# A change to a kernel

A Trainium2 kernel in raw Bass. Each change is traced through the code before it is run; then its result is given, and at the end why.

## The inputs

The reference program's inputs, by name, type and shape:

~~~text
x: float32 [3125, 128]
src: int32 [50000]
dst: int32 [50000]
edge_type_8: int32 [50000]
node_type_8: int32 [3125]
L0_gnn_Wk: float32 [2, 8, 128, 128]
L0_gnn_Wq: float32 [2, 8, 128, 128]
L0_gnn_Wv: float32 [2, 8, 128, 128]
L0_gnn_Wa: float32 [2, 8, 128, 128]
L0_gnn_pri: float32 [2, 8, 8]
L0_gnn_Watt: float32 [2, 8, 8, 16, 16]
L0_gnn_Wmsg: float32 [2, 8, 8, 16, 16]
L0_gnn_skip: float32 [2, 8]
L0_gnn_ln_g: float32 [2, 128]
L0_gnn_ln_b: float32 [2, 128]
L0_gnn_Wff: float32 [128, 128]
L0_gnn_bff: float32 [128]
L1_gnn_W_self: float32 [128, 128]
L1_gnn_b_self: float32 [128]
L1_gnn_W_neigh: float32 [128, 128]
L1_gnn_b_neigh: float32 [128]
L2_gnn_lin_w: float32 [128, 128]
L2_gnn_lin_b: float32 [128]
L2_gnn_weight: float32 [3, 128, 128]
L2_gnn_w_ih: float32 [384, 128]
L2_gnn_w_hh: float32 [384, 128]
L2_gnn_b_ih: float32 [384]
L2_gnn_b_hh: float32 [384]
L3_gnn_W1: float32 [128, 256]
L3_gnn_att_src1: float32 [4, 64]
L3_gnn_att_dst1: float32 [4, 64]
L3_gnn_b1: float32 [256]
L3_gnn_W2: float32 [256, 128]
L3_gnn_att_src2: float32 [1, 128]
L3_gnn_att_dst2: float32 [1, 128]
L3_gnn_b2: float32 [128]
~~~

## The kernel

This version passes the check below. Parts that the changes do not touch are left out, as marked.

~~~python
from contextlib import ExitStack, contextmanager
import numpy as np
import concourse.bass as bass
from concourse import mybir
F32 = mybir.dt.float32
F16 = mybir.dt.float16
BF16 = mybir.dt.bfloat16
I32 = mybir.dt.int32
ALU = mybir.AluOpType
ACT = mybir.ActivationFunctionType
AX = mybir.AxisListType
ds = bass.ds
P = 128
D = 128
BIG = 3.0e38
LN_EPS = 1e-05
class Chain:
    def __init__(self, eng, sem, done=0):
        self.eng, self.sem, self.done, self.offset = eng, sem, done, 0
    def link(self, ins):
        ins.then_inc(self.sem, 1)
        self.done += 1
        self.eng.wait_ge(self.sem, self.offset + self.done)
    def enter(self, i, steps):
        self.offset, self.first, self.steps = i * steps, self.done, steps
    def leave(self, rounds):
        assert self.done - self.first == self.steps, (self.done - self.first, self.steps)
        self.offset, self.done = 0, self.first + rounds * self.steps
def flat(ap):
    return ap.rearrange("p a b -> p (a b)")
def over_last(ap, n):
    return ap.unsqueeze(2).to_broadcast([ap.shape[0], ap.shape[1], n])
def over_mid(ap, n):
    return ap.unsqueeze(1).to_broadcast([ap.shape[0], n, ap.shape[1]])
# ... lines 35 to 37 left out
def signal(nc, name):
    num = turn.pop(0)
    handle = nc.alloc_semaphore(name=name, num=num)
    yield handle
    nc.gpsimd.sem_clear(handle)
    nc.release_semaphore(handle)
    turn.append(num)
def free(eng, *sems, by=1):
    for sem in sems:
        eng.sem_inc(sem, by)
class Shapes:
    def __init__(self, nodes, edges):
        self.N, self.E = nodes, edges
        self.NT = -(-nodes // P)
        self.NP = self.NT * P
# ... lines 53 to 55 left out
        self.T = -(-most // 32) * 32
        assert self.NT == 25 and self.EP == 125 and self.T == 416
class Edges:
    def __init__(self, sb, nc, s, name, detailed):
# ... lines 60 to 65 stand in the diff
            self.cut = sb(f"{name}_cut", [P, s.T], F32)
            self.gather = nc.dram_tensor(f"{name}_gather", [P, s.T * P], BF16, kind="Internal").ap()
            self.scatter = nc.dram_tensor(f"{name}_scatter", [P, s.T * P], BF16, kind="Internal").ap()
def constants(nc, k):
    with nc.Block() as block:
        @block.gpsimd
        def _(pool):
            pool.iota(k.iota[:, :], [[1, P]], base=0, channel_multiplier=0,
                      allow_small_or_imprecise_dtypes=True).then_inc(k.s_iota, 1)
            pool.iota(k.iota16[:, :], [[1, k.s.T]], base=0, channel_multiplier=0,
                      allow_small_or_imprecise_dtypes=True).then_inc(k.s_iota, 1)
            pool.iota(k.iota_p[:, :], [[0, 1]], base=0, channel_multiplier=1,
                      allow_small_or_imprecise_dtypes=True).then_inc(k.s_iota, 1)
            pool.iota(k.ident[:, :], [[1, P]], base=0, channel_multiplier=-1,
                      allow_small_or_imprecise_dtypes=True).then_inc(k.s_iota, 1)
        @block.vector
        def _(dve):
            chain = Chain(dve, k.s_const)
            dve.wait_ge(k.s_iota, 4)
            chain.link(dve.tensor_scalar(k.upto[:, :], k.ident[:, :], 0.0, -1.0, ALU.is_le, ALU.mult))
            chain.link(dve.tensor_scalar(k.ident[:, :], k.ident[:, :], 0.0, None, ALU.is_equal))
            chain.link(dve.memset(k.ones16[:, :], 1.0))
            chain.link(dve.memset(k.zeros16[:, :], 0.0))
            chain.link(dve.memset(k.ones[:, :], 1.0))
def bucket_edges(nc, k, order, key_d, node_d, type_d, name, refine):
    s = k.s
    T, NT, EP, ET = s.T, s.NT, s.EP, s.ET
    CH = 500
    NCH = NT * ET // CH
    half = NCH // 4
    TC = T // 104
    assert CH * NCH == NT * ET and NCH % 4 == 0
    with ExitStack() as ctx:
        def sb(n, shape, dt):
            return ctx.enter_context(nc.sbuf_tensor(f"{name}_{n}", shape, dt))
        def sem(n):
            return ctx.enter_context(signal(nc, f"{name}_{n}"))
        key = sb("key", [EP, ET], I32)
        node = sb("node_in", [EP, ET], I32)
# ... lines 105 to 108 left out
        U = sb("U", [EP, ET], F32)
        W = sb("W", [EP, ET], F32)
# ... lines 111 to 113 left out
        outer = ExitStack()
        with outer:
            def sbo(n, shape, dt):
                return outer.enter_context(nc.sbuf_tensor(f"{name}_{n}", shape, dt))
            onehot = sbo("onehot", [EP, NT, ET], F16)
            total = sbo("total", [EP, NT, ET], F32)
# ... lines 120 to 129 left out
            s_in = sem("s_in")
            s_hot = sem("s_hot")
            s_mm = sem("s_mm")
            s_ev = sem("s_ev")
            s_tiles = sem("s_tiles")
            s_out = sem("s_out")
            s_dve = sem("s_dve")
# ... lines 137 to 139 left out
            with nc.Block() as block:
                @block.sync
                def _(sp):
                    sp.dma_start(key[:, :], key_d.rearrange("(p t) -> p t", p=EP)).then_inc(s_in, 16)
                    sp.dma_start(node[:, :], node_d.rearrange("(p t) -> p t", p=EP)).then_inc(s_in, 16)
                    if type_d is not None:
                        sp.dma_start(typ[:, :], type_d.rearrange("(p t) -> p t", p=EP)).then_inc(s_in, 16)
# ... lines 147 to 150 left out
                def _(dve):
                    c = Chain(dve, s_dve)
                    dve.wait_ge(s_in, 48 if type_d is not None else 32)
                    c.link(dve.tensor_scalar(work[:, :], key[:, :], 7, None, ALU.arith_shift_right))
                    c.link(dve.tensor_copy(bucket[:, :], work[:, :]))
                    dve.tensor_tensor(onehot[:, :, :], over_mid(bucket[:, :], NT),
                                      over_last(k.iota16[0:EP, 0:NT], ET), ALU.is_equal).then_inc(s_hot, 1)
# ... lines 158 to 166 left out
                    c.link(dve.tensor_scalar(tix[:, :], k.iota_p[0:EP, :].to_broadcast([EP, TC]), float(TC), None, ALU.mult))
                    c.link(dve.tensor_tensor(tix[:, :], tix[:, :], k.iota[0:EP, 0:TC], ALU.add))
                    dve.wait_ge(s_ev, NCH + 4)
                    c.link(dve.tensor_reduce(count[:, :], total[:, :, :], AX.X, ALU.add))
                    c.link(dve.tensor_scalar(count[:, :], count[:, :], 127.0, None, ALU.add))
                    c.link(dve.tensor_copy(counti[:, :], count[:, :]))
                    c.link(dve.tensor_scalar(counti[:, :], counti[:, :], 7, None, ALU.arith_shift_right))
                    c.link(dve.tensor_copy(tiles[:, :], counti[:, :]))
# ... lines 175 to 180 stand in the diff
                    for b in range(NT):
                        last = dve.tensor_tensor_scan(total[:, b, :], total[:, b, :], total[:, b, :],
                                                      startc[:, b:b + 1], ALU.add, ALU.max)
# ... lines 184 to 186 left out
                    c.link(dve.tensor_tensor(bef_f, bef_f, hot_f, ALU.mult))
# ... lines 188 to 194 left out
                def _(pe):
                    pe.wait_ge(s_hot, 1)
# ... lines 197 to 206 left out
                def _(act):
                    free(act, s_ev, by=4)
                    for half_at in range(2):
                        dst = tot_f if half_at == 0 else bef_f
                        with act.Fori(0, half) as i:
                            for u in range(4):
                                act.wait_ge(s_mm, i * 4 + (half_at * NCH + u + 1))
                                act.activation(dst[:, ds(i * (4 * CH) + u * CH, CH)],
                                               k.psum[0:EP, 4 * half_at + u, 0:CH], ACT.Copy).then_inc(s_ev, 1)
        PER, SETS = 4, 4
# ... lines 217 to 219 left out
        s_oh = [sem(f"s_oh{h}") for h in range(SETS)]
        s_u = [sem(f"s_u{h}") for h in range(SETS)]
        s_w = [sem(f"s_w{h}") for h in range(SETS)]
        s_used = [sem(f"s_used{h}") for h in range(SETS)]
# ... lines 224 to 299 left out
def sort_tiles(nc, k, order):
    s = k.s
    T = s.T
    B = -(-T // P)
    width = [min(P, T - b * P) for b in range(B)]
    G = 8
    R = T // (2 * G)
    with ExitStack() as ctx:
        def sb(n, shape, dt):
            return ctx.enter_context(nc.sbuf_tensor(f"st_{n}", shape, dt))
        def sem(n):
            return ctx.enter_context(signal(nc, f"st_{n}"))
# ... lines 312 to 318 left out
        node = sb("node", [P, T], F16)
# ... lines 320 to 322 left out
        hot = sb("hot", [P, 2, G, P], F16)
        out = sb("out", [P, T, 2], F32)
        s_d, s_key = sem("s_d"), sem("s_key")
        s_bc, s_less, s_rank, s_hot, s_mv, s_out = (pair_of(n) for n in (
            "s_bc", "s_less", "s_rank", "s_hot", "s_mv", "s_out"))
# ... lines 328 to 337 left out
        with nc.Block() as block:
            @block.vector
            def _(dve):
                c = Chain(dve, s_d)
                U, W = k.pair[:, :, 0], k.pair[:, :, 1]
# ... lines 343 to 410 left out
            def _(act):
                free(act, *s_out)
                with act.Fori(0, R) as i:
                    for h in range(2):
                        act.wait_ge(s_mv[h], i + 2)
                        act.nop(nofuse=True)
                        act.activation(flat(out[:, ds(i * (2 * G) + h * G, G), :]), k.psum[:, 6 + h, 0:2 * G],
                                       ACT.Copy).then_inc(s_out[h], 1)
        G2 = 16
        R2 = T // (2 * G2)
        s_tr, s_rows, s_flags, s_back, s_d2 = (sem(n) for n in ("s_tr", "s_rows", "s_flags", "s_back", "s_d2"))
        s_wide, s_oh, s_w, s_ohs, s_ws = (pair_of(n) for n in ("s_wide", "s_oh", "s_w", "s_ohs", "s_ws"))
        rows = sb("rows", [P, B, P], F32)
        first = sb("first", [P, B, P], F32)
# ... lines 425 to 497 left out
        def sb(n, shape, dt):
            return ctx.enter_context(nc.sbuf_tensor(n, shape, dt))
        self.sb = sb
        self.iota = sb("iota", [P, P], F32)
        self.iota16 = sb("iota16", [P, s.T], F16)
        self.iota_p = sb("iota_p", [P, 1], F32)
        self.ident = sb("ident", [P, P], F32)
# ... lines 505 to 508 left out
        self.psum = ctx.enter_context(nc.psum_tensor("psum", [P, 8, 512], F32))
        self.s_got = [ctx.enter_context(nc.semaphore(f"s_got{q}")) for q in range(4)]
        self.got = 0
# ... lines 512 to 519 left out
            def _(pe):
                for c in range(chunks):
                    if c >= 8:
                        pe.wait_ge(s_taken[c % 2], (c - 8) // 2 + 1)
                    produce(pe, c, c % 8).then_inc(s_full, 1)
            @block.scalar
            def _(act):
                for c in range(0, chunks, 2):
                    act.wait_ge(s_full, c + 1)
                    take(lambda dst, src: act.activation(dst, src, ACT.Copy), c, c % 8).then_inc(s_taken[0], 1)
            @block.vector
            def _(dve):
                for c in range(1, chunks, 2):
                    dve.wait_ge(s_full, c + 1)
                    take(lambda dst, src: dve.tensor_copy(dst, src), c, c % 8).then_inc(s_taken[1], 1)
# ... lines 535 to 537 left out
    parts = chunked(k.s.NT, 4)
# ... lines 539 to 548 left out
    parts = chunked(k.s.NT, 4)
# ... lines 550 to 561 left out
    parts = chunked(k.s.NT, per)
# ... lines 563 to 573 left out
def typed_linear(nc, k, name, x_t, w_d, out, silu=False):
    s = k.s
    types = w_d.shape[0]
    parts = chunked(s.NP, 512)
# ... lines 578 to 584 left out
        acc = k.psum[:, :, :].rearrange("p a b -> p (a b)")[:, 0:s.NP]
        with nc.Block() as block:
            @block.sync
            def _(sp):
                sp.dma_start(w[:, :, :], w_d.rearrange("t i o -> i t o")).then_inc(s_w, 16)
# ... lines 590 to 600 left out
            def _(pe):
                pe.wait_ge(s_w, 16)
                for t in range(types):
                    pe.wait_ge(s_xm, t + 1)
                    for c, (a, n) in enumerate(parts):
                        last = pe.matmul(k.psum[:, c, 0:n], w[:, t, :], xm[:, t % 2, a:a + n],
                                         start=t == 0, stop=t == types - 1)
                    last.then_inc(s_mm, 1)
            @block.scalar
            def _(act):
                act.wait_ge(s_mm, types)
                if silu:
                    act.activation(xm[:, 0, :], acc, ACT.Sigmoid).then_inc(s_sig, 1)
                else:
                    act.activation(out[:, :], acc, ACT.Copy)
def layer_norm(nc, k, name, x, gain=None, shift=None):
    s = k.s
    NT = s.NT
# ... lines 619 to 623 left out
        s_d = ctx.enter_context(signal(nc, f"{name}_s_d"))
# ... lines 625 to 643 left out
            def _(act):
                act.wait_ge(s_x, 1)
                act.activation(sq[:, :, :], x[:, :, :], ACT.Square).then_inc(s_a, 1)
                act.wait_ge(s_x, 2)
                act.activation(r[:, :], v[:, :], ACT.Sqrt).then_inc(s_a, 1)
GRP = 4
RND = 4
def tile_registers(eng, n, name):
    return [eng.alloc_register(f"{name}{u}") for u in range(n)]
def load_tiles(eng, order, regs, t0, tiles):
    eng.load(regs, order.tile[0:1, ds(t0, len(regs))])
    return [eng.snap(r, min_val=0, max_val=tiles - 1) for r in regs]
def attend_rows(nc, k, name, order, rows, table, width, score, at, heads, queries, peaks, acc):
    s = k.s
    NT = s.NT
# ... lines 659 to 673 left out
    with ExitStack() as ctx:
        def sb(n, shape, dt):
            return ctx.enter_context(nc.sbuf_tensor(f"{name}_{n}", shape, dt))
        def sem(n):
            return ctx.enter_context(signal(nc, f"{name}_{n}"))
        def sems(n):
            return [sem(f"{n}{q}") for q in range(RND)]
        got = sb("got", [P, RND, GRP, width], F32)
        idx = sb("idx", [P, RND, GRP], I32)
# ... lines 683 to 685 left out
        hot = sb("hot", [P, 2, TG, P], F32)
# ... lines 687 to 706 left out
        s_idx, s_hot, s_again, s_q, s_pk, s_used, s_kept, s_diff, s_exp, s_wtd = (sems(n) for n in (
            "s_idx", "s_hot", "s_again", "s_q", "s_pk", "s_used", "s_kept", "s_diff", "s_exp", "s_wtd"))
        s_sum, s_acc = (sems(n) for n in ("s_sum", "s_acc"))
# ... lines 710 to 713 left out
        s_got, had = k.s_got, k.got
# ... lines 715 to 728 left out
        def loaded(eng, regs, place, n=GRP):
            return [eng.snap(r, min_val=0, max_val=NT - 1) for r in regs[place * n:(place + 1) * n]]
        def in_rounds(eng, position, behind, links=None):
# ... lines 732 to 747 left out
        with nc.Block() as block:
# ... lines 749 to 929 left out
            def _(dve):
# ... lines 931 to 1016 left out
                def subtract(r, b, q):
# ... lines 1018 to 1031 left out
                def add(r, q, u):
                    if here(r):
# ... lines 1034 to 1038 left out
                        dve.wait_ge(s_acc[(u - 1) % GRP], r * RND + (q + 1 if u < 1 else q + 2))
                        dve.tensor_tensor(to, to, k.psum[:, SUM_BANK + u, 0:FW], ALU.add).then_inc(s_acc[u], 1)
                def position(r, b, q):
# ... lines 1042 to 1069 left out
                        scan(r - 1)
                        rescale(r - 2)
                        load_round(dve, add_regs, r, 1 - ADD)
                        load_round(dve, rise_regs, r - 1, 0)
# ... lines 1074 to 1142 stand in the diff
        s_in = ctx.enter_context(signal(nc, f"{name}_s_in"))
        with nc.Block() as block:
            @block.sync
            def _(sp):
                for dst, src in pairs:
                    sp.dma_start(dst, src).then_inc(s_in, 16)
                sp.wait_ge(s_in, 16 * len(pairs))
            @block.vector
            def _(dve):
                for where, value in fill:
                    dve.memset(where, value)
def row_bcast(vec):
    return vec.unsqueeze(0).to_broadcast([P, vec.shape[0]])
def steps(nc, name, body):
    with ExitStack() as ctx:
        s_d = ctx.enter_context(signal(nc, f"{name}_s_d"))
        with nc.Block() as block:
            @block.vector
            def _(dve):
                body(Chain(dve, s_d).link, dve)
def relation_weights(nc, k, name, w_d, pri_d, out, pri):
    heads, rels, hs = w_d.shape[0], w_d.shape[1], w_d.shape[2]
    with ExitStack() as ctx:
        s_z = ctx.enter_context(signal(nc, f"{name}_s_z"))
        s_in = ctx.enter_context(signal(nc, f"{name}_s_in"))
        s_d = ctx.enter_context(signal(nc, f"{name}_s_d"))
        n_in = 16 * heads * (2 if pri is not None else 1)
        with nc.Block() as block:
            @block.vector
            def _(dve):
                dve.memset(out[:, :, :], 0.0).then_inc(s_z, 1)
                if pri is not None:
                    c = Chain(dve, s_d)
                    dve.wait_ge(s_in, n_in)
                    c.link(dve.tensor_scalar(pri[:, :], pri[:, :], 1.0 / float(np.sqrt(hs)), None, ALU.mult))
                    c.link(dve.tensor_tensor(out[:, :, :], out[:, :, :], over_last(pri[:, :], D), ALU.mult))
            @block.sync
            def _(sp):
                sp.wait_ge(s_z, 1)
                for h in range(heads):
                    at = slice(h * hs, (h + 1) * hs)
# ... lines 1184 to 1187 left out
def relation_table(nc, k, name, k_t, v_t, wk, wv, table):
    s = k.s
    rels = wk.shape[1]
    half = rels // 2
    rows = table.rearrange("(n r) c -> n r c", r=rels)
    with ExitStack() as ctx:
# ... lines 1194 to 1197 left out
        s_st = [ctx.enter_context(signal(nc, f"{name}_s_st{i}")) for i in range(2)]
# ... lines 1199 to 1210 left out
            def empty(eng, j, side, copy):
                eng.wait_ge(s_mm, j + 1)
                if j >= 2:
                    eng.wait_ge(s_st[j % 2], 16 * (j // 2))
                b0 = 4 * (j % 2) + 2 * side
                return copy(out[:, j % 2, :, side * D:(side + 1) * D],
                            k.psum[:, b0:b0 + 2, :].rearrange("p a (r c) -> p (a r) c", c=D))
            @block.scalar
            def _(act):
                for j in range(s.NT):
                    empty(act, j, 0, lambda d, x: act.activation(d, x, ACT.Copy)).then_inc(s_a, 1)
            @block.vector
            def _(dve):
                for j in range(s.NT):
                    empty(dve, j, 1, lambda d, x: dve.tensor_copy(d, x)).then_inc(s_v, 1)
            @block.sync
            def _(sp):
                for j in range(s.NT):
                    sp.wait_ge(s_a, j + 1)
                    sp.wait_ge(s_v, j + 1)
                    sp.dma_start(rows[j * P:(j + 1) * P, :, :], out[:, j % 2, :, :]).then_inc(s_st[j % 2], 16)
                sp.wait_ge(s_st[0], 16 * ((s.NT + 1) // 2))
                sp.wait_ge(s_st[1], 16 * (s.NT // 2))
def store_table(nc, k, name, src, table, fill=()):
    load_rows(nc, k, name, [(table.rearrange("(t p) c -> p t c", p=P), src)], fill)
def graph_transformer(nc, k, l, X, order, W, table):
    s = k.s
    NT, NP = s.NT, s.NP
    heads, rels = W["pri"].shape[1], W["pri"].shape[2]
    FW = D + heads
    n = f"g{l}"
    with ExitStack() as outer:
        def sb(nm, shape, dt, where=outer):
            return where.enter_context(nc.sbuf_tensor(f"{n}_{nm}", shape, dt))
        peaks = sb("peaks", [P, NT, heads], F32)
        acc = sb("acc", [P, NT * FW], F32)
# ... lines 1247 to 1249 left out
                x_t = sb("x_t", [P, NP], F32, c2)
# ... lines 1251 to 1271 left out
        with ExitStack() as ctx:
            agg = sb("agg", [P, NT, D], F32, ctx)
            a_t = sb("a_t", [P, NP], F32, ctx)
# ... lines 1275 to 1281 left out
            def normalise(link, dve):
                a3 = acc[:, :].rearrange("p (t c) -> p t c", c=FW)
# ... lines 1284 to 1296 left out
            with nc.Block() as block:
                @block.scalar
                def _(act):
                    act.activation(sk[:, :], sk[:, :], ACT.Sigmoid).then_inc(s_sk, 1)
                @block.vector
                def _(dve):
# ... lines 1303 to 1309 left out
                    link(dve.tensor_tensor(agg[:, :, :], agg[:, :, :], X[:, :, :], ALU.subtract))
                    link(dve.tensor_tensor(agg[:, :, :], agg[:, :, :], over_last(al[:, :], D), ALU.mult))
                    link(dve.tensor_tensor(X[:, :, :], X[:, :, :], agg[:, :, :], ALU.add))
            layer_norm(nc, k, f"{n}_ln", X, gain[:, 0, :], gain[:, 1, :])
def split3_steps(link, dve, src, parts, rest):
    link(dve.tensor_copy(parts[0], src))
    link(dve.tensor_tensor(rest, src, parts[0], ALU.subtract))
# ... lines 1317 to 1364 stand in the diff
        steps(nc, "sage_fin", finish)
    layer_norm(nc, k, "sage_ln", X)
def transpose_weights(nc, k, name, w, wt, n):
# ... lines 1368 to 1374 stand in the diff
    with ExitStack() as outer:
        def sb(nm, shape, dt, where=outer):
            return where.enter_context(nc.sbuf_tensor(f"ggn_{nm}", shape, dt))
        w = sb("w", [P, 7, D], F32)
        wt = sb("wt", [P, 7, D], F32)
        wm = sb("wm", [P, rounds, D], F32)
        bias = sb("bias", [P, 7, D], F32)
        H = sb("H", [P, NT, D], F32)
# ... lines 1383 to 1389 stand in the diff
            (w[:, 6, :], W["lin_w"]), (wm[:, :, :], W["weight"].rearrange("l i o -> i l o")),
            (flat(bias[:, 0:3, :]), row_bcast(W["b_ih"])), (flat(bias[:, 3:6, :]), row_bcast(W["b_hh"])),
            (bias[:, 6, :], row_bcast(W["lin_b"]))])
        transpose_weights(nc, k, "ggn_wt", w, wt, 7)
        steps(nc, "ggn_b", lambda link, dve: link(
            dve.tensor_tensor(bias[:, 0:2, :], bias[:, 0:2, :], bias[:, 3:5, :], ALU.add)))
        transpose_all(nc, k, "ggn_xt", X, h_t)
        linear(nc, k, "ggn_lin", [h_t], [wt[:, 6, :]], D, lambda a, m: H[:, a:a + m, :])
        steps(nc, "ggn_lb", lambda link, dve: link(
            dve.tensor_tensor(H[:, :, :], H[:, :, :], over_mid(bias[:, 6, :], NT), ALU.add)))
        for r in range(rounds):
# ... lines 1401 to 1411 stand in the diff
    layer_norm(nc, k, "ggn_ln", X)
def gru(nc, k, n, H, h_t, a_t, wt, bias):
    s = k.s
    parts = chunked(s.NT, 4)
    with ExitStack() as ctx:
        def sb(nm, shape, dt):
            return ctx.enter_context(nc.sbuf_tensor(f"{n}_{nm}", shape, dt))
        g = sb("gates", [P, 2, 4, 4, D], F32)
        t = sb("t", [P, 2, 4, D], F32)
        s_mm, s_g, s_rz, s_n, s_tanh, s_d = (ctx.enter_context(signal(nc, f"{n}_{x}"))
# ... lines 1422 to 1437 left out
            def _(act):
                for c, (a, m) in enumerate(parts):
                    act.wait_ge(s_g, c + 1)
                    rz = g[:, c % 2, 0:m, 0:2, :]
                    act.activation(rz, rz, ACT.Sigmoid).then_inc(s_rz, 1)
                    act.wait_ge(s_n, c + 1)
                    act.activation(t[:, c % 2, 0:m, :], t[:, c % 2, 0:m, :], ACT.Tanh).then_inc(s_tanh, 1)
# ... lines 1445 to 1465 left out
def gat(nc, k, n, in_t, ws, heads, width, att_src, att_dst, order, table, out):
    s = k.s
    NT = s.NT
    row = width + heads
    hw = width // heads
    with ExitStack() as outer:
        def sb(nm, shape, dt, where=outer):
            return where.enter_context(nc.sbuf_tensor(f"{n}_{nm}", shape, dt))
# ... lines 1474 to 1507 left out
def attention_network(nc, k, X, order, W, table1, table2):
    s = k.s
    NT, NP = s.NT, s.NP
    f1 = W["W1"].shape[1]
    with ExitStack() as outer:
        def sb(nm, shape, dt, where=outer):
            return where.enter_context(nc.sbuf_tensor(f"gat_{nm}", shape, dt))
        wrow = sb("wrow", [P, 2, f1], F32)
        o1 = sb("o1", [P, NT, f1], F32)
        x_t = flat(o1[:, :, :])[:, 0:NP]
# ... lines 1518 to 1539 left out
                def _(act):
                    act.wait_ge(s_n, 1)
                    act.activation(neg[:, :, :], neg[:, :, :], ACT.Exp).then_inc(s_e, 1)
# ... lines 1543 to 1554 left out
def load_nodes(nc, k, x, node_type, X):
# ... lines 1556 to 1558 left out
    with ExitStack() as ctx:
# ... lines 1560 to 1562 left out
        s_in = ctx.enter_context(signal(nc, "ln_s_in"))
        s_d = ctx.enter_context(signal(nc, "ln_s_d"))
        with nc.Block() as block:
            @block.vector
            def _(dve):
# ... lines 1568 to 1570 left out
                dve.memset(k.type_row[:, s.N:s.NP], -1.0).then_inc(s_z, 1)
                dve.wait_ge(s_in, 16 * 5)
# ... lines 1573 to 1575 left out
            def _(sp):
                sp.wait_ge(s_z, 1)
                sp.dma_start(X[:, 0:full, :], x[0:full * P, :].rearrange("(t p) c -> p t c", p=P)).then_inc(s_in, 16)
                sp.dma_start(X[0:left, full, :], x[full * P:s.N, :]).then_inc(s_in, 16)
                sp.dma_start(raw_row[:, :], row_bcast(node_type)).then_inc(s_in, 16)
                with nc.allow_non_contiguous_dma("node types by column, once"):
                    sp.dma_start(raw_col[:, 0:full], node_type[0:full * P].rearrange("(t p) -> p t", p=P)).then_inc(s_in, 16)
                    sp.dma_start(raw_col[0:left, full:full + 1], node_type[full * P:s.N].unsqueeze(1)).then_inc(s_in, 16)
# ... lines 1584 to 1589 left out
        def _(sp):
            sp.dma_start(out[0:full * P, :].rearrange("(t p) c -> p t c", p=P), X[:, 0:full, :]).then_inc(s_out, 16)
            sp.dma_start(out[full * P:s.N, :], X[0:left, full, :]).then_inc(s_out, 16)
            sp.wait_ge(s_out, 32)
def group(arrays, prefix):
    return {n[len(prefix):]: a for n, a in arrays.items() if n.startswith(prefix)}
def gnn_program(nc, a, out):
    s = Shapes(a["x"].shape[0], a["src"].shape[0])
    turn[:] = range(FIRST_SEMAPHORE, LAST_SEMAPHORE + 1)
    def dram(n, shape):
        return nc.dram_tensor(n, shape, F32, kind="Internal").ap()
    w1 = group(a, "L0_gnn_")
    rels = w1["pri"].shape[2]
    gat_w = group(a, "L3_gnn_")
    heads, f1 = gat_w["att_src1"].shape[0], gat_w["W1"].shape[1]
    with ExitStack() as ctx:
        k = Kit(nc, ctx, s)
# ... lines 1607 to 1619 stand in the diff
            steps(nc, "keep", lambda link, dve: link(dve.tensor_copy(X0[:, :, :], X[:, :, :])))
            table = dram("relation_table", [s.NP * rels, 2 * D])
            for l in range(w1["Wk"].shape[0]):
                graph_transformer(nc, k, l, X, by_dst, w1, table)
            with nc.sbuf_tensor("e_t", [P, s.NP], F32) as e_t, nc.sbuf_tensor("wff", [P, 2, D], F32) as wff:
                load_rows(nc, k, "ff_ld", [(wff[:, 0, :], w1["Wff"]), (wff[:, 1, :], row_bcast(w1["bff"]))])
                transpose_all(nc, k, "ff_t", X, e_t)
                linear(nc, k, "ff", [e_t], [wff[:, 0, :]], D, lambda t, m: X[:, t:t + m, :])
                def residual(link, dve):
                    link(dve.tensor_tensor(X[:, :, :], X[:, :, :], over_mid(wff[:, 1, :], s.NT), ALU.add))
# ... lines 1630 to 1637 stand in the diff
def kernel(**inputs):
    import concourse.bacc as bacc
    from concourse.bass_utils import run_bass_kernel_spmd
    nc = bacc.Bacc("TRN2", target_bir_lowering=False, num_devices=1)
    arrays, aps = {}, {}
    for name, value in inputs.items():
# ... lines 1644 to 1651 left out
~~~

## The check

Each version is built for the chip and then run in the instruction-level simulator with its race detector on. The run must end, and the outputs must be finite and agree with the reference within bounds. A version can fail by a data race, a semaphore race, a deadlock, NaN or inf, wrong values, a read of memory that it has not written, or a refusal by the build. The simulator fills memory that was never written with NaN and refuses most reads of bytes that still belong to an earlier tile. The race detector takes semaphore waits and drains, with what follows from them, as order. Queue order serves between TensorE's matmuls and transposes, except in the row-tile case below; on another engine it does not order a compute instruction's write after an earlier compute instruction's read, whatever the distance. It also counts as data races, when nothing orders them, two engines on one PSUM bank and 32-partition quadrant, reads included; two matmuls from different row tiles of one tiling mode into one bank and quadrant; and two Pool instructions in which different Q7 cores both read or both write the same 16 partitions, the cores being counted from each operand's start partition. A wait on an engine's compute instruction covers its earlier compute instructions. Most reads of SBUF or PSUM bytes last written under another tensor's name are refused, padding included.

## Change 1, to the kernel above

~~~diff
--- before.py
+++ after.py
@@ -60,6 +60,7 @@
         self.row = sb(f"{name}_row", [P, s.T], I32)
         self.local = sb(f"{name}_local", [P, s.T], F32)
         self.tile = sb(f"{name}_tile", [1, s.T + 16], I32)
+        self.first = sb(f"{name}_first", [1, s.NT + 1], I32)
         if detailed:
             self.node = sb(f"{name}_node", [P, s.T], I32)
             self.last = sb(f"{name}_last", [P, s.T], F32)
@@ -175,6 +176,7 @@
                     c.link(dve.tensor_tensor_scan(start[:, :], tiles[:, :], tiles[:, :], 0.0, ALU.add, ALU.max))
                     c.link(dve.tensor_tensor(start[:, :], start[:, :], tiles[:, :], ALU.subtract))
                     c.link(dve.tensor_scalar(startc[:, :], start[:, :], float(P), None, ALU.mult))
+                    c.link(dve.tensor_copy(order.first[0:1, 0:NT], start[0:1, :]))
                     c.link(dve.tensor_tensor(tbl[:, :, :], over_mid(start[:, :], TC), over_last(tix[:, :], NT), ALU.is_le))
                     c.link(dve.tensor_reduce(tsum[:, :], tbl[:, :, :], AX.X, ALU.add))
                     dve.tensor_scalar(tnum[:, :], tsum[:, :], -1.0, None, ALU.add).then_inc(s_tiles, 1)
@@ -1074,69 +1076,6 @@
                     if q == 2:
                         split(r - 1)
                 in_rounds(dve, position, 3, (c, 11))
-def gather_sum(nc, k, name, order, rows, table, width, acc):
-    s = k.s
-    rounds = s.T // (GRP * RND)
-    with ExitStack() as ctx:
-        def sb(n, shape, dt):
-            return ctx.enter_context(nc.sbuf_tensor(f"{name}_{n}", shape, dt))
-        def sems(n, m=RND):
-            return [ctx.enter_context(signal(nc, f"{name}_{n}{q}")) for q in range(m)]
-        got = sb("got", [P, RND, GRP, width], F32)
-        idx = sb("idx", [P, RND, GRP], I32)
-        hot = sb("hot", [P, RND, GRP, P], F32)
-        s_idx, s_hot, s_used = (sems(n) for n in ("s_idx", "s_hot", "s_used"))
-        s_got, had = k.s_got, k.got
-        k.got += rounds * 16 * GRP
-        s_acc = sems("s_acc", GRP)
-        with nc.Block() as block:
-            @block.scalar
-            def _(act):
-                with act.Fori(0, rounds) as i:
-                    for q in range(RND):
-                        act.wait_ge(s_used[q], i + 1)
-                        act.activation(idx[:, q, :], rows[:, ds((i * RND + q) * GRP, GRP)],
-                                       ACT.Copy).then_inc(s_idx[q], 1)
-            @block.gpsimd
-            def _(pool):
-                with pool.Fori(0, rounds) as i:
-                    for q in range(RND):
-                        pool.wait_ge(s_idx[q], i + 1)
-                        pool.wait_ge(s_used[q], i + 1)
-                        pool.nop(nofuse=True)
-                        for u in range(GRP):
-                            pool.indirect_dma_start(
-                                got[:, q, u, :], None, table[:, :],
-                                bass.IndirectOffsetOnAxis(ap=idx[:, q, u:u + 1], axis=0)).then_inc(s_got[q], 16)
-            @block.tensor
-            def _(pe):
-                free(pe, *s_used)
-                with pe.Fori(0, rounds) as i:
-                    for q in range(RND):
-                        pe.wait_ge(s_got[q], i * (16 * GRP) + (had + 16 * GRP))
-                        pe.wait_ge(s_hot[q], i + 1)
-                        for u in range(GRP):
-                            pe.wait_ge(s_acc[u], i * RND + (q + 1))
-                            last = pe.matmul(k.psum[:, u, 0:width], hot[:, q, u, :], got[:, q, u, :],
-                                             start=True, stop=True)
-                        last.then_inc(s_used[q], 1)
-            @block.vector
-            def _(dve):
-                free(dve, *s_acc)
-                regs = tile_registers(dve, GRP * RND, f"{name}_dve")
-                with dve.Fori(0, rounds) as i:
-                    node_tile = load_tiles(dve, order, regs, i * (GRP * RND), s.NT)
-                    for q in range(RND):
-                        g0 = (i * RND + q) * GRP
-                        dve.wait_ge(s_used[q], i + 1)
-                        dve.tensor_tensor(hot[:, q, :, :], over_mid(k.iota[:, :], GRP),
-                                          over_last(order.local[:, ds(g0, GRP)], P), ALU.is_equal).then_inc(s_hot[q], 1)
-                    for q in range(RND):
-                        for u in range(GRP):
-                            at = acc[:, u % 2, ds(node_tile[q * GRP + u] * width, width)]
-                            dve.wait_ge(s_used[q], i + 2)
-                            dve.wait_ge(s_acc[(u - 2) % GRP], i * RND + (q + 1 if u < 2 else q + 2))
-                            dve.tensor_tensor(at, at, k.psum[:, u, 0:width], ALU.add).then_inc(s_acc[u], 1)
 NEG_SLOPE = 0.2
 def load_rows(nc, k, name, pairs, fill=()):
     with ExitStack() as ctx:
@@ -1317,48 +1256,210 @@
     link(dve.tensor_copy(parts[1], rest))
     link(dve.tensor_tensor(rest, rest, parts[1], ALU.subtract))
     link(dve.tensor_copy(parts[2], rest))
-def sage(nc, k, X, order, W, table):
+def adjacency(nc, k, order, adj):
+    s = k.s
+    T, NT, NP = s.T, s.NT, s.NP
+    RING, BATCH = 4, 16
+    half = 4 * 512
+    rows = adj.rearrange("(t p) c -> t p c", p=P)
+    with ExitStack() as ctx:
+        def sb(n, shape, dt):
+            return ctx.enter_context(nc.sbuf_tensor(f"adj_{n}", shape, dt))
+        def sem(n):
+            return ctx.enter_context(signal(nc, f"adj_{n}"))
+        wide = sb("wide", [P, NP], F16)
+        node = sb("node", [P, T], F32)
+        hot_s = sb("hot_s", [P, RING, NP], F16)
+        hot_d = sb("hot_d", [P, RING, P], F16)
+        zero = sb("zero", [P, 512], F16)
+        cum = sb("cum", [P, 3, NP], F32)
+        row = sb("row", [P, 2, NP], F32)
+        s_wide, s_hot, s_zero, s_tile, s_row, s_d = (sem(n) for n in (
+            "s_wide", "s_hot", "s_zero", "s_tile", "s_row", "s_d"))
+        s_cum = [sem(f"s_cum{h}") for h in range(2)]
+        s_st = [sem(f"s_st{h}") for h in range(2)]
+        acc = flat(k.psum[:, :, :])
+        with nc.Block() as block:
+            @block.gpsimd
+            def _(pool):
+                pool.iota(wide[:, :], [[1, NP]], base=-(NP // 2), channel_multiplier=0,
+                          allow_small_or_imprecise_dtypes=True).then_inc(s_wide, 1)
+                for j in range(NT):
+                    for h in range(2):
+                        pool.wait_ge(s_cum[h], j + 2)
+                    if j >= 2:
+                        pool.wait_ge(s_st[j % 2], 16 * (j // 2))
+                    if j == 0:
+                        pool.tensor_copy(row[:, 0, :], cum[:, 0, :]).then_inc(s_row, 1)
+                    else:
+                        pool.tensor_tensor(row[:, j % 2, :], cum[:, j % 3, :], cum[:, (j - 1) % 3, :],
+                                           ALU.subtract).then_inc(s_row, 1)
+            @block.vector
+            def _(dve):
+                c = Chain(dve, s_d)
+                dve.memset(zero[:, :], 0.0).then_inc(s_zero, 1)
+                c.link(dve.tensor_scalar(node[:, :], order.node[:, :], float(-(NP // 2)), None, ALU.add))
+                dve.wait_ge(s_wide, 1)
+                with dve.Fori(0, T // RING) as i:
+                    for q in range(RING):
+                        t = ds(i * RING + q, 1)
+                        dve.wait_ge(s_tile, i * RING + (q + 1))
+                        dve.tensor_scalar(hot_d[:, q, :], k.iota16[:, 0:P], order.local[:, t], None, ALU.is_equal)
+                        dve.tensor_scalar(hot_s[:, q, :], wide[:, :], node[:, t], None, ALU.is_equal).then_inc(s_hot, 1)
+            @block.tensor
+            def _(pe):
+                free(pe, s_tile, by=RING)
+                regs = tile_registers(pe, BATCH, "adj_pe")
+                pe.wait_ge(s_zero, 1)
+                for b in range(7):
+                    pe.matmul(k.psum[:, b, :], zero[:, 0:P], zero[:, :], start=True, stop=False, skip_group_check=True)
+                with pe.Fori(0, T // BATCH) as i:
+                    node_tile = load_tiles(pe, order, regs, i * BATCH, NT)
+                    for u in range(BATCH):
+                        q = u % RING
+                        pe.wait_ge(s_hot, i * BATCH + (u + 1))
+                        for b in range(7):
+                            a, n = b * 512, min(512, NP - b * 512)
+                            if b in (0, 4):
+                                pe.wait_ge(s_cum[b // 4], node_tile[u] + 1)
+                            last = pe.matmul(k.psum[:, b, 0:n], hot_d[:, q, :], hot_s[:, q, a:a + n],
+                                             start=False, stop=False, skip_group_check=True)
+                        last.then_inc(s_tile, 1)
+            @block.scalar
+            def _(act):
+                free(act, *s_cum)
+                reg = act.alloc_register("adj_end")
+                for j in range(NT):
+                    if j < NT - 1:
+                        act.load(reg, order.first[0:1, j + 1:j + 2])
+                        act.wait_ge(s_tile, act.snap(reg, min_val=0, max_val=T) + RING)
+                    else:
+                        act.wait_ge(s_tile, T + RING)
+                    if j >= 2:
+                        act.wait_ge(s_row, j - 1)
+                    act.activation(cum[:, j % 3, 0:half], acc[:, 0:half], ACT.Copy).then_inc(s_cum[0], 1)
+                    act.activation(cum[:, j % 3, half:NP], acc[:, half:NP], ACT.Copy).then_inc(s_cum[1], 1)
+            @block.sync
+            def _(sp):
+                for j in range(NT):
+                    sp.wait_ge(s_row, j + 1)
+                    sp.dma_start(rows[j], row[:, j % 2, :]).then_inc(s_st[j % 2], 16)
+                sp.wait_ge(s_st[0], 16 * ((NT + 1) // 2))
+                sp.wait_ge(s_st[1], 16 * (NT // 2))
+def columns_of(NP):
+    return [(b, b * 512, min(512, NP - b * 512)) for b in range(-(-NP // 512))]
+def neighbours(nc, k, X, adj, adj_t, total, degree):
+    s = k.s
+    NT, NP = s.NT, s.NP
+    RING = 3
+    rows = adj.rearrange("(t p) c -> t p c", p=P)
+    rows_t = adj_t.rearrange("(t p) c -> p t c", p=P)
+    parts = columns_of(NP)
+    C = len(parts)
+    with ExitStack() as ctx:
+        def sb(n, shape, dt):
+            return ctx.enter_context(nc.sbuf_tensor(f"nb_{n}", shape, dt))
+        def sem(n):
+            return ctx.enter_context(signal(nc, f"nb_{n}"))
+        a = sb("a", [P, RING, NP], F32)
+        flip = sb("flip", [P, 2, NT, P], F32)
+        part = sb("part", [P, NT], F32)
+        s_in = [sem(f"s_in{q}") for q in range(RING)]
+        s_st = [sem(f"s_st{h}") for h in range(2)]
+        s_tr, s_act, s_dve, s_d = (sem(n) for n in ("s_tr", "s_act", "s_dve", "s_d"))
+        def taken(eng, group):
+            by_act, by_dve = (group + 1) // 2, group // 2
+            if by_act:
+                eng.wait_ge(s_act, by_act)
+            if by_dve:
+                eng.wait_ge(s_dve, by_dve)
+        with nc.Block() as block:
+            @block.sync
+            def _(sp):
+                def store(j):
+                    taken(sp, (j + 1) * C)
+                    with nc.allow_non_contiguous_dma("blocks of the transpose"):
+                        sp.dma_start(rows_t[:, :, j * P:(j + 1) * P], flip[:, j % 2, :, :]).then_inc(s_st[j % 2], 16)
+                for j in range(NT):
+                    if j >= RING:
+                        sp.wait_ge(s_tr, C * (j - RING + 1))
+                    sp.dma_start(a[:, j % RING, :], rows[j]).then_inc(s_in[j % RING], 16)
+                    if j >= RING:
+                        store(j - RING)
+                for j in range(NT - RING, NT):
+                    store(j)
+                sp.wait_ge(s_st[0], 16 * ((NT + 1) // 2))
+                sp.wait_ge(s_st[1], 16 * (NT // 2))
+            @block.tensor
+            def _(pe):
+                for j in range(NT):
+                    q = j % RING
+                    pe.wait_ge(s_in[q], 16 * (j // RING + 1))
+                    for b, at, n in parts:
+                        pe.matmul(k.psum[:, b, 0:n], X[:, j, :], a[:, q, at:at + n], start=j == 0, stop=j == NT - 1)
+                        taken(pe, j * C + b)
+                        for u in range(n // P):
+                            last = pe.transpose(k.psum[:, 7, u * P:(u + 1) * P], a[:, q, at + u * P:at + (u + 1) * P],
+                                                k.ident[:, :])
+                        last.then_inc(s_tr, 1)
+            def empty(eng, j, b, at, n, copy):
+                if j >= 2:
+                    eng.wait_ge(s_st[j % 2], 16 * (j // 2))
+                    eng.wait_ge(s_d, 2 * (j - 1))
+                eng.wait_ge(s_tr, j * C + b + 1)
+                return copy(flip[:, j % 2, at // P:(at + n) // P, :], k.psum[:, 7, 0:n].rearrange("p (a b) -> p a b", b=P))
+            @block.scalar
+            def _(act):
+                for j in range(NT):
+                    for b, at, n in parts:
+                        if (j * C + b) % 2 == 0:
+                            empty(act, j, b, at, n, lambda d, x: act.activation(d, x, ACT.Copy)).then_inc(s_act, 1)
+                act.wait_ge(s_tr, NT * C)
+                act.activation(total[:, 0:4 * 512], flat(k.psum[:, 0:4, :]), ACT.Copy)
+            @block.vector
+            def _(dve):
+                c = Chain(dve, s_d)
+                dve.memset(degree[:, :], 0.0)
+                for j in range(NT):
+                    for b, at, n in parts:
+                        if (j * C + b) % 2 == 1:
+                            empty(dve, j, b, at, n, lambda d, x: dve.tensor_copy(d, x)).then_inc(s_dve, 1)
+                    taken(dve, (j + 1) * C)
+                    c.link(dve.tensor_reduce(part[:, :], flip[:, j % 2, :, :], AX.X, ALU.add))
+                    c.link(dve.tensor_tensor(degree[:, :], degree[:, :], part[:, :], ALU.add))
+                dve.wait_ge(s_tr, NT * C)
+                dve.tensor_copy(total[:, 4 * 512:NP], flat(k.psum[:, 4:7, :])[:, 0:NP - 4 * 512])
+def sage(nc, k, X, W, adj, adj_t):
     s = k.s
     NT = s.NT
-    width = D + 4
     with ExitStack() as outer:
         def sb(nm, shape, dt, where=outer):
             return where.enter_context(nc.sbuf_tensor(f"sage_{nm}", shape, dt))
-        acc = sb("acc", [P, 2, NT * width], F32)
-        with ExitStack() as ctx:
-            row = sb("row", [P, NT, width], F32, ctx)
-            def fill(link, dve):
-                link(dve.memset(row[:, :, D:width], 1.0))
-                link(dve.tensor_copy(row[:, :, 0:D], X[:, :, :]))
-            steps(nc, "sage_fill", fill)
-            store_table(nc, k, "sage_store", row[:, :, :], table, [(acc[:, :, :], 0.0)])
-        gather_sum(nc, k, "sage_e", order, order.row, table, width, acc)
+        m_t = sb("m_t", [P, s.NP], F32)
+        cnt = sb("cnt", [P, NT], F32)
+        neighbours(nc, k, X, adj, adj_t, m_t, cnt)
         mean = sb("mean", [P, NT, D], F32)
         x_t = sb("x_t", [P, s.NP], F32)
-        m_t = sb("m_t", [P, s.NP], F32)
         some = sb("some", [P, NT], F32)
-        cnt = sb("cnt", [P, NT], F32)
         w = sb("w", [P, 2, D], F32)
         wt = sb("wt", [P, 2, D], F32)
         bias = sb("bias", [P, 2, D], F32)
         y = sb("y", [P, NT, D], F32)
+        z = sb("z", [P, NT, D], F32)
         load_rows(nc, k, "sage_ld", [(w[:, 0, :], W["W_self"]), (w[:, 1, :], W["W_neigh"]),
                                      (bias[:, 0, :], row_bcast(W["b_self"])), (bias[:, 1, :], row_bcast(W["b_neigh"]))])
-        def average(link, dve):
-            a3 = acc[:, 0, :].rearrange("p (t c) -> p t c", c=width)
-            link(dve.tensor_tensor(acc[:, 0, :], acc[:, 0, :], acc[:, 1, :], ALU.add))
-            link(dve.tensor_scalar(some[:, :].unsqueeze(2), a3[:, :, D:D + 1], 0.0, None, ALU.is_gt))
-            link(dve.tensor_scalar(cnt[:, :].unsqueeze(2), a3[:, :, D:D + 1], 1.0, None, ALU.max))
-            link(dve.reciprocal(cnt[:, :], cnt[:, :]))
-            link(dve.tensor_tensor(mean[:, :, :], a3[:, :, 0:D], over_last(cnt[:, :], D), ALU.mult))
-            link(dve.tensor_tensor(y[:, :, :], over_last(some[:, :], D), over_mid(bias[:, 1, :], NT), ALU.mult))
-            link(dve.tensor_tensor(y[:, :, :], y[:, :, :], over_mid(bias[:, 0, :], NT), ALU.add))
-        steps(nc, "sage_avg", average)
         transpose_weights(nc, k, "sage_wt", w, wt, 2)
         transpose_all(nc, k, "sage_xt", X, x_t)
-        transpose_all(nc, k, "sage_mt", mean, m_t)
-        linear(nc, k, "sage_lin", [x_t, m_t], [wt[:, 0, :], wt[:, 1, :]], D, lambda a, m: mean[:, a:a + m, :])
+        linear(nc, k, "sage_self", [x_t], [wt[:, 0, :]], D, lambda a, m: y[:, a:a + m, :])
+        linear(nc, k, "sage_lin", [m_t], [wt[:, 1, :]], D, lambda a, m: mean[:, a:a + m, :])
         def finish(link, dve):
+            link(dve.tensor_scalar(some[:, :], cnt[:, :], 0.0, None, ALU.is_gt))
+            link(dve.tensor_scalar(cnt[:, :], cnt[:, :], 1.0, None, ALU.max))
+            link(dve.reciprocal(cnt[:, :], cnt[:, :]))
+            link(dve.tensor_tensor(mean[:, :, :], mean[:, :, :], over_last(cnt[:, :], D), ALU.mult))
+            link(dve.tensor_tensor(z[:, :, :], over_last(some[:, :], D), over_mid(bias[:, 1, :], NT), ALU.mult))
+            link(dve.tensor_tensor(y[:, :, :], y[:, :, :], over_mid(bias[:, 0, :], NT), ALU.add))
+            link(dve.tensor_tensor(y[:, :, :], y[:, :, :], z[:, :, :], ALU.add))
             link(dve.tensor_tensor(y[:, :, :], y[:, :, :], mean[:, :, :], ALU.add))
             link(dve.tensor_scalar(y[:, :, :], y[:, :, :], 0.0, None, ALU.max))
             link(dve.tensor_tensor(X[:, :, :], X[:, :, :], y[:, :, :], ALU.add))
@@ -1368,7 +1469,58 @@
     def produce(pe, c, bank):
         return pe.transpose(k.psum[:, bank, 0:D], w[:, c, :], k.ident[:, :])
     banked(nc, k, name, n, produce, lambda copy, c, bank: copy(wt[:, c, :], k.psum[:, bank, 0:D]))
-def gated_graph(nc, k, X, order, W, table):
+class Stream:
+    def __init__(self, nc, ctx, name, matrix, ring):
+        self.rows = matrix.rearrange("(t p) c -> t p c", p=P)
+        self.ring, self.asked, self.n = ring, 0, matrix.shape[0] // P
+        self.parts = len(columns_of(matrix.shape[1]))
+        self.buf = ctx.enter_context(nc.sbuf_tensor(f"{name}_buf", [P, ring, matrix.shape[1]], F32))
+        self.s_in = [ctx.enter_context(signal(nc, f"{name}_in{q}")) for q in range(ring)]
+        self.s_used = ctx.enter_context(signal(nc, f"{name}_used"))
+    def ask(self, sp):
+        g = self.asked
+        self.asked += 1
+        if g >= self.ring:
+            sp.wait_ge(self.s_used, self.parts * (g - self.ring + 1))
+        sp.dma_start(self.buf[:, g % self.ring, :], self.rows[g % self.n]).then_inc(self.s_in[g % self.ring], 16)
+def ask_ahead(nc, k, name, stream):
+    with nc.Block() as block:
+        @block.sync
+        def _(sp):
+            for q in range(stream.ring):
+                stream.ask(sp)
+def dense_sum(nc, k, name, r, rounds, M, stream, out_t):
+    s = k.s
+    NT, NP = s.NT, s.NP
+    parts = columns_of(NP)
+    done = len(parts) * ((r + 1) * NT - 1)
+    with nc.Block() as block:
+        @block.sync
+        def _(sp):
+            while stream.asked < min((r + 1) * NT + stream.ring, rounds * NT):
+                stream.ask(sp)
+        @block.tensor
+        def _(pe):
+            for j in range(NT):
+                g = r * NT + j
+                q = g % stream.ring
+                pe.wait_ge(stream.s_in[q], 16 * (g // stream.ring + 1))
+                for b, at, n in parts:
+                    pe.matmul(k.psum[:, b, 0:n], M[:, j, :], stream.buf[:, q, at:at + n],
+                              start=j == 0, stop=j == NT - 1).then_inc(stream.s_used, 1)
+        @block.scalar
+        def _(act):
+            for b, at, n in parts:
+                if b % 2 == 0:
+                    act.wait_ge(stream.s_used, done + b + 1)
+                    act.activation(out_t[:, at:at + n], k.psum[:, b, 0:n], ACT.Copy)
+        @block.vector
+        def _(dve):
+            for b, at, n in parts:
+                if b % 2 == 1:
+                    dve.wait_ge(stream.s_used, done + b + 1)
+                    dve.tensor_copy(out_t[:, at:at + n], k.psum[:, b, 0:n])
+def gated_graph(nc, k, X, W, adj_t):
     s = k.s
     NT, NP = s.NT, s.NP
     rounds = W["weight"].shape[0]
@@ -1383,7 +1535,8 @@
         h_t = sb("h_t", [P, NP], F32)
         a_t = sb("a_t", [P, NP], F32)
         M = sb("M", [P, NT, D], F32)
-        acc = sb("acc", [P, 2, NT * D], F32)
+        stream = Stream(nc, outer, "ggn_adj", adj_t, 5)
+        ask_ahead(nc, k, "ggn_ask", stream)
         load_rows(nc, k, "ggn_ld", [
             (w[:, 0:3, :], W["w_ih"].rearrange("(a p) c -> p a c", p=P)),
             (w[:, 3:6, :], W["w_hh"].rearrange("(a p) c -> p a c", p=P)),
@@ -1401,11 +1554,7 @@
             n = f"ggn{r}"
             transpose_all(nc, k, f"{n}_ht", H, h_t)
             linear(nc, k, f"{n}_m", [h_t], [wm[:, r, :]], D, lambda a, m: M[:, a:a + m, :])
-            store_table(nc, k, f"{n}_st", M[:, :, :], table, [(acc[:, :, :], 0.0)])
-            gather_sum(nc, k, f"{n}_e", order, order.node, table, D, acc)
-            steps(nc, f"{n}_s", lambda link, dve: link(
-                dve.tensor_tensor(flat(M[:, :, :]), acc[:, 0, :], acc[:, 1, :], ALU.add)))
-            transpose_all(nc, k, f"{n}_at", M, a_t)
+            dense_sum(nc, k, f"{n}_sum", r, rounds, M, stream, a_t)
             gru(nc, k, n, H, h_t, a_t, wt, bias)
         steps(nc, "ggn_fin", lambda link, dve: link(
             dve.tensor_tensor(X[:, :, :], X[:, :, :], H[:, :, :], ALU.add)))
@@ -1607,13 +1756,13 @@
         k.type_col = k.sb("type_col", [P, s.NT], F32)
         X = k.sb("X", [P, s.NT, D], F32)
         by_dst = Edges(k.sb, nc, s, "by_dst", True)
-        by_src = Edges(k.sb, nc, s, "by_src", False)
         constants(nc, k)
         with nc.sbuf_tensor("pair", [P, s.T, 2], F16) as pair:
             k.pair = pair
             bucket_edges(nc, k, by_dst, a["dst"], a["src"], a["edge_type_8"], "bd", True)
             sort_tiles(nc, k, by_dst)
-        bucket_edges(nc, k, by_src, a["src"], a["dst"], None, "bs", False)
+        adj, adj_t = dram("adjacency", [s.NP, s.NP]), dram("adjacency_t", [s.NP, s.NP])
+        adjacency(nc, k, by_dst, adj)
         with nc.sbuf_tensor("type_row", [P, s.NP], F32) as type_row, nc.sbuf_tensor("X0", [P, s.NT, D], F32) as X0:
             k.type_row = type_row
             load_nodes(nc, k, a["x"], a["node_type_8"], X)
@@ -1630,8 +1779,8 @@
                     link(dve.tensor_tensor(X[:, :, :], X[:, :, :], X0[:, :, :], ALU.add))
                 steps(nc, "ff_r", residual)
         layer_norm(nc, k, "ff_ln", X)
-        sage(nc, k, X, by_src, group(a, "L1_gnn_"), dram("sage_table", [s.NP, D + 4]))
-        gated_graph(nc, k, X, by_dst, group(a, "L2_gnn_"), dram("message_table", [s.NP, D]))
+        sage(nc, k, X, group(a, "L1_gnn_"), adj, adj_t)
+        gated_graph(nc, k, X, group(a, "L2_gnn_"), adj_t)
         attention_network(nc, k, X, by_dst, gat_w, dram("gat_table1", [s.NP, f1 + heads]),
                           dram("gat_table2", [s.NP, D + 1]))
         store_nodes(nc, k, X, out)
~~~

### Trace

1. Hunks in order.
 - `Edges` gains `first` [1, 26] I32.
 - `bucket_edges` gains one linked DVE copy of `start[0:1, :]` into `order.first`.
 - `gather_sum` goes, with its PSUM banks 0-3, its semaphores and its `k.got` increment.
 - `adjacency` is new: banks 0-6, `cum`, `row`, `s_tile`, `s_cum`, `s_row`, `s_st`, DRAM `adj`.
 - `columns_of` and `neighbours` are new: banks 0-6 for sums, bank 7 for transposes, DRAM `adj_t`.
 - `sage` is rewritten around `m_t` and `cnt`.
 - `Stream`, `ask_ahead` and `dense_sum` are new, with a five-slot buffer. `gated_graph` uses them.
 - `gnn_program` drops `by_src` and calls the new functions.

2. Is `order.first` written before it is read? The copy writes columns 0..24. `act.load(reg, order.first[0:1, j + 1:j + 2])` runs for j=0..23 and reads columns 1..24, four blocks later. Column 25 is never read. `startc` is `start` times P, so `start` counts edge tiles, which is the unit of `s_tile`. The copy is linked. Whether another engine counts `s_dve` is in left-out lines.

3. `adjacency`, hot ring. `free(pe, s_tile, by=RING)` makes 4. DVE at tile t waits t+1: t=0..3 pass, t=4 needs 5, so PE tile 0 must be done with slot 0. The last, t=415, needs 416, so tile 411 is done. PE waits `s_hot` t+1. The increment sits on `hot_s`, and that wait covers the earlier `hot_d` write. Loop trips: 416/4=104 and 416/16=26, equal tile counts.

4. Can PE add into a bank that ACT is reading? ACT at j waits `s_tile` >= first[j+1]+4, so all tiles before node tile j+1 are complete. PE's first tile of node tile j+1 waits `s_cum[0]` >= j+2 before bank 0 and `s_cum[1]` >= j+2 before bank 4. Starting from the freed 1, these mean ACT's read j of banks 0-3 and 4-6 has finished. At j=0 PE passes with 1. At j=24 ACT needs 420 = 4+416, exactly the final value. Spare tiles have all starts below them, so their number is 24 and no wait goes beyond 25. Were node tile 0 empty, ACT could start before the zeroing matmuls; roughly 50000 edges over 25 node tiles make that remote.

5. Accumulation bits. Seven matmuls with `start=True` cover 512 columns and 128 partitions of banks 0-6 with zeros, setting every bit. All later ones use `start=False`, so they add. The Trainium skill's PSUM page allows a synchronised read in mid-group. Row j is `cum` j minus `cum` j-1, exact for small integer counts.

6. `cum` and `row` rings. ACT at j writes slot j%3, last read by Pool trip j-2; the wait `s_row` >= j-1 means trips 0..j-2 are done. For j=3 that is 2, trips 0 and 1. Pool waits both `s_cum` at j+2. Pool at j=2 waits `s_st[0]` >= 16, at j=24 `s_st[0]` >= 192, twelve stores, the last of them store 22. The final waits are 13 and 12 stores, right for 25. Pool operands are all SBUF and all start at partition 0, so each core keeps to its own partitions.

7. Values of the one-hots. `wide` spans -1600..1599, exact in F16. `node` is shifted by -1600 in F32. `hot_d` is [edge, local dst] and `hot_s` is [edge, src], so the product is A[dst, src]. The removed code compared `order.local` over all T columns in the same way, and its product depended on padding slots matching nothing useful; how padding is coded is left out.

8. `neighbours`, bank 7. PE at group g waits `(g+1)//2` ACT copies and `g//2` DVE copies: g=1 gives 1 and 0, g=2 gives 1 and 1, g=174 gives 87 and 87. These are all groups before g, so the bank is never read and written together, nor read by two engines at once. Sum matmuls go to banks 0-6. Final reads wait `s_tr` >= 175; ACT takes banks 0-3 and DVE banks 4-6, 1152 columns.

9. Could SP and the copies block each other? SP issues loads 0-2, then at j=3 waits `s_tr` >= 7, loads and stores block 0. Copies of block 2 need store 0 and `s_d` >= 2, both reachable after block 0. SP at j=5 waits 21, PE's end of block 2, with store 0 already issued at trip 3. At SP j=24 the wait is 154, block 21, whose copies need store 19, issued at trip 22. The tail stores 22, 23 and 24 follow, and the copies of block 24 need only store 22. No cycle closes.

10. Races inside it. `flip[j%2]` is rewritten after the store (`s_st`) and after the reduce (`s_d` >= 2(j-1)). The unsignalled `degree` memset is followed by a linked reduce, whose wait covers it before the add reads `degree`. Load j overwrites `a` after `s_tr` >= 7(j-2), the last transpose of block j-3, which also covers that block's matmuls. Every row and column block of `adj_t` is stored.

11. Sense of the sums. The removed `sage` gathered over `by_src`, keyed on src. Now sum over d of X[d]·A[d, s] gives [feature, s] in `m_t`, and reducing `flip` gives the count per src. Scaling after the linear is equivalent, as its bias is added afterwards under `some`. GGN multiplies M[src] by `adj_t[src, dst]`, keyed on dst, also right.

12. Do padding rows of X bring NaN? Row tile 24 is now a matmul operand in full, against zeros in A. Its initial memset is not printed. Layer norm has an epsilon and the linears yield finite rows from finite input, so a NaN would need an unseen source. This stays the least certain value.

13. `Stream`. Ask g=5 waits 7·1, block 0 used. Round 0 asks up to g=29, waiting 7·25=175. PE in round 1 at g=25 waits `s_in[0]` >= 96, the sixth fill. Each slot has one DMA in flight, as a refill follows PE's own wait on the preceding one. Readout of bank b waits `done + b + 1`, with `done`=168 in round 0, so PE has left that bank. The last round asks nothing beyond `rounds * NT`.

14. Space and counters. `adjacency` takes about 100 KB per partition. GGN has a 64000 B stream, five 12800 B tensors including X, about 12 KB of weights and 20 KB of gates. With the order tables that is near 175 KB, under the 208 KiB the Trainium skill's SBUF page gives. Removing `gather_sum` takes both its `s_got` increments and its `k.got` addition, so later `had` values agree.

15. Forecast. The riskiest access is ACT reading banks 0-6 while PE goes on accumulating; `pe.wait_ge(s_cum[b // 4], node_tile[u] + 1)` with ACT's wait on `first` closes it. No fault was found on the printed lines. What is left is padding content and the builder's treatment of the register waits. A pass is expected.

Verdict before the run: it passes the check (chance of passing: 77 in 100).

### Result

The version was refused by the build.

~~~text
loaded_wait: it waits on a semaphore against a value that is loaded from memory and that nothing bounds; a chip waits for ever on a negative one: load it with value_load(min_val=, max_val=), which asserts them, or wait against max(value, 0): ['Activation_tmp_2413', 'Activation_tmp_2421', 'Activation_tmp_2429', 'Activation_tmp_2438', 'Activation_tmp_2447', 'Activation_tmp_2456', 'Activation_tmp_2465', 'Activation_tmp_2474', 'Activation_tmp
~~~

## Trying a fix

The build refuses waits whose count is loaded from memory and nothing bounds. The names shown, `Activation_tmp_2413` onward, are ScalarE's; the list is cut. In `adjacency` the change added `act.load(reg, order.first[0:1, j + 1:j + 2])` and `act.wait_ge(s_tile, act.snap(reg, min_val=0, max_val=T) + RING)`, for j = 0 to 23. The bounds given to `snap` only declare 0 to T; the message does not count them as a bound. PE makes the same slip: `node_tile[u] + 1` comes from `load_tiles`, also a load and a `snap`, whether or not the cut part names it. The repair here asserts the ranges: both waits take `value_load`. `load_tiles` stays, because the other printed callers use it for addresses. The counts and order stay as they were.

~~~diff
--- before.py
+++ after.py
@@ -1310,17 +1310,16 @@
             def _(pe):
                 free(pe, s_tile, by=RING)
-                regs = tile_registers(pe, BATCH, "adj_pe")
                 pe.wait_ge(s_zero, 1)
                 for b in range(7):
                     pe.matmul(k.psum[:, b, :], zero[:, 0:P], zero[:, :], start=True, stop=False, skip_group_check=True)
                 with pe.Fori(0, T // BATCH) as i:
-                    node_tile = load_tiles(pe, order, regs, i * BATCH, NT)
                     for u in range(BATCH):
                         q = u % RING
+                        node_tile = pe.value_load(order.tile[0:1, ds(i * BATCH + u, 1)], min_val=0, max_val=NT - 1)
                         pe.wait_ge(s_hot, i * BATCH + (u + 1))
                         for b in range(7):
                             a, n = b * 512, min(512, NP - b * 512)
                             if b in (0, 4):
-                                pe.wait_ge(s_cum[b // 4], node_tile[u] + 1)
+                                pe.wait_ge(s_cum[b // 4], node_tile + 1)
                             last = pe.matmul(k.psum[:, b, 0:n], hot_d[:, q, :], hot_s[:, q, a:a + n],
                                              start=False, stop=False, skip_group_check=True)
@@ -1329,9 +1328,8 @@
             def _(act):
                 free(act, *s_cum)
-                reg = act.alloc_register("adj_end")
                 for j in range(NT):
                     if j < NT - 1:
-                        act.load(reg, order.first[0:1, j + 1:j + 2])
-                        act.wait_ge(s_tile, act.snap(reg, min_val=0, max_val=T) + RING)
+                        end = act.value_load(order.first[0:1, j + 1:j + 2], min_val=0, max_val=T)
+                        act.wait_ge(s_tile, end + RING)
                     else:
                         act.wait_ge(s_tile, T + RING)
~~~

`value_load` with both limits is a form the message asks for, and both loaded waits of `adjacency` now use it. Every tile number should lie in 0 to 24 and every start in 0 to 416, so the assertions should hold. The risks are the registers and branches of 24 asserted loads on ScalarE and 16 in PE's loop body, and numerical or ordering faults that the refusal hid, with the padding rows of `X` the least certain. Chance of passing: 72 in 100.

The patched version passed the check.

The run confirms that the refusal is gone and the outputs hold in the simulator; the patched version was not run on a chip. The patch cures the fault, keeping the waits but giving up PE's one load of 16 registers; its PE hunk was not tested alone. "other printed callers" is false: after the change the only printed calls of `load_tiles` are in `adjacency`; whether left-out lines call it cannot be told. For an empty node tile 0, ACT still needs a wait on the zeroing matmuls.

## Why change 1 failed

The message supplies the rule: a wait target from memory needs a load that asserts its range, or a clamp at 0. In the printed lines before the change, wait targets came from loop counters and counts fixed at build time. The removed `gather_sum` used loaded values only in an address, `ds(node_tile[q * GRP + u] * width, width)`, so the rule did not touch its loads.

On a chip. The build refuses this version, so no program exists and nothing reaches a chip.

The trace in hindsight. Step 4 went wrong by omission. It worked through both loaded targets purely as numbers, and never asked whether a wait may take its value from memory through `load` and `snap`. Step 2 quoted the load and checked who writes the bytes, which columns are read and in what unit, but not whether the load bounds its value. Step 15 reduced the matter to "the builder's treatment of the register waits" and forecast a pass.

The sign was in the diff: the removed `gather_sum` waited on expressions such as `i * RND + (q + 1 if u < 2 else q + 2)`, whereas `adjacency` is the first printed code to put a loaded value inside `wait_ge`.

Step 4 also noted that an empty node tile 0 would let ACT pass on the freed 4 before the zeroing matmuls, and set it aside as remote. The patched version keeps that dependence on the data; its pass does not show that such an input is safe. The ring and semaphore counts of steps 3, 6, 8, 9 and 13 recount correctly.

To carry over. When a change first uses a value loaded from memory as a semaphore target, check that the load itself asserts its range, as `value_load(min_val=, max_val=)` does, or that the value is clamped at 0. Bounds passed to `snap` did not satisfy this build, though the same helper serves for addresses.
